# Graph attention, Mamba, GRU-gated graph attention and mixture-of-experts over a batch

A Trainium2 kernel in Tile, and a series of changes to it. Each change is traced through the code, then its result is given.

Weights are loaded once into `const`, and some are folded together through a temporary pool `once` that `stage.close()` releases before `io`, `work` and `small` open. Each batch element is a generator, `element(b)`, that loads `x` and runs `gnn0`, `mamba`, `gnn1` and `moe` on it before storing the result. The driving loop keeps up to `AHEAD` elements under way and calls `next` on each once a round, oldest first, so the code of several elements interleaves. Matrix products and transposes go through eight PSUM banks of the tag `bank`; the scalar, vector and gpsimd engines do the rest in SBUF tiles. Data dependences and slot releases order the instructions: a tile takes a slot of its tag at its first write, and the first writes of one tag keep code order.

## The inputs

The reference program's inputs, by name, type and shape:

~~~text
x: float32 [32, 512, 256]
adj: int32 [32, 512, 512]
L0_gnn_W: float32 [256, 256]
L0_gnn_a: float32 [512]
L0_ffn_W_in: float32 [256, 1160]
L0_ffn_conv_w: float32 [640, 4]
L0_ffn_conv_b: float32 [640]
L0_ffn_dt_bias: float32 [8]
L0_ffn_A_log: float32 [8]
L0_ffn_D: float32 [8]
L0_ffn_norm_w: float32 [512]
L0_ffn_W_out: float32 [512, 256]
L0_ffn_W_lin: float32 [256, 256]
L0_ffn_b_lin: float32 [256]
L1_gnn_W: float32 [256, 256]
L1_gnn_a: float32 [512, 1]
L1_gnn_w_ih: float32 [768, 256]
L1_gnn_w_hh: float32 [768, 256]
L1_gnn_b_ih: float32 [768]
L1_gnn_b_hh: float32 [768]
L1_ffn_sW1: float32 [256, 256]
L1_ffn_sb1: float32 [256]
L1_ffn_sW2: float32 [256, 128]
L1_ffn_sb2: float32 [128]
L1_ffn_sW3: float32 [128, 256]
L1_ffn_sb3: float32 [256]
L1_ffn_eW1: float32 [4, 256, 128]
L1_ffn_eb1: float32 [4, 128]
L1_ffn_eW2: float32 [4, 128, 64]
L1_ffn_eb2: float32 [4, 64]
L1_ffn_eW3: float32 [4, 64, 256]
L1_ffn_eb3: float32 [4, 256]
L1_ffn_gW: float32 [256, 4]
L1_ffn_gb: float32 [4]
~~~

## The kernel

This version passes the check below.

~~~python
from contextlib import ExitStack
import numpy as np
import concourse.bacc as bacc
import concourse.bass as bass
import concourse.tile as tile
from concourse import mybir
from concourse.bass_utils import run_bass_kernel_spmd
from concourse._compat import with_exitstack
F32 = mybir.dt.float32
I32 = mybir.dt.int32
U32 = mybir.dt.uint32
AF = mybir.ActivationFunctionType
ALU = mybir.AluOpType
AX = mybir.AxisListType
P = 128
N = 512
T = N // P
D = 256
KD = D // P
HEADS = 8
NP = HEADS // 2
HD = 64
EPS = 1e-5
LOG1P_TERMS = 7
@with_exitstack
def adj_ffn_kernel(ctx: ExitStack, tc: tile.TileContext, i: dict, out: bass.AP):
    nc = tc.nc
    x_in, adjT_in = i["x"], i["adjT"]
    B = x_in.shape[0]
    const = ctx.enter_context(tc.tile_pool(name="const", bufs=1))
    psum = ctx.enter_context(tc.tile_pool(name="psum", bufs=8, space=bass.MemoryType.PSUM))
    def bank(name):
        return psum.tile([P, 512], F32, tag="bank", name=name)
    def big(name):
        return work.tile([P, T, N], F32, tag="big", name=name, bufs=4)
    def row(name, tag="row", bufs=3):
        return work.tile([P, N], F32, tag=tag, name=name, bufs=bufs)
    stage = ExitStack()
    once = stage.enter_context(tc.tile_pool(name="once", bufs=1))
    ones = const.tile([P, P], F32, name="ones")
    nc.gpsimd.memset(ones, 1.0)
    ident = const.tile([P, P], F32, name="ident")
    le = const.tile([P, P], F32, name="le")
    for t_, op, cm, step in ((ident, ALU.is_equal, 1, -1), (le, ALU.is_ge, -1, 1)):
        nc.gpsimd.affine_select(out=t_, in_=ones, pattern=[[step, P]], compare_op=op, fill=0.0, base=0,
                                channel_multiplier=cm)
    before = const.tile([P, 4, 4], F32, name="before")
    nc.gpsimd.affine_select(out=before, in_=ones[:, :16].rearrange("p (e f) -> p e f", e=4),
                            pattern=[[1, 4], [-1, 4]], compare_op=ALU.is_gt, fill=0.0, base=0,
                            channel_multiplier=0)
    pair_of = const.tile([4, 2, P], F32, name="pair_of")
    nc.vector.tensor_copy(pair_of.rearrange("e j (s g) -> e (j s) g", s=2),
                          ident[0:4, 0:4].unsqueeze(2).to_broadcast([4, 4, HD]))
    heads = const.tile([P, 2, HEADS], F32, name="heads")
    nc.vector.tensor_reduce(heads.rearrange("p u h -> p (u h)"),
                            ident.rearrange("p (c m) -> p m c", c=T)[:, :16, :], AX.X, ALU.add)
    kinds = const.tile([P, 2], F32, name="kinds")
    nc.vector.tensor_reduce(kinds, heads, AX.X, ALU.add)
    head = const.tile([P, HEADS], F32, name="head")
    nc.vector.tensor_add(head, heads[:, 0, :], heads[:, 1, :])
    kind1 = const.tile([P, HD], F32, name="kind1")
    nc.vector.tensor_copy(kind1, kinds[:, 1:].to_broadcast([P, HD]))
    mhalf = const.tile([P, T], F32, name="mhalf")
    nc.gpsimd.memset(mhalf, -0.5)
    def load(name, shape, src, pool=const):
        t_ = pool.tile(shape, F32, name=name)
        nc.sync.dma_start(t_, src)
        return t_
    def kchunks(ap):
        return ap.rearrange("(k p) o -> p k o", p=P)
    def gat_columns(l, w):
        ab = once.tile([P, 2 * D], F32, name="ab", tag="ab")
        nc.sync.dma_start(ab, i[f"L{l}_gnn_a"].partition_broadcast(P))
        w1 = const.tile([P, KD, P], F32, name=f"w1_{l}")
        prod = once.tile([P, D], F32, name="prod", tag="prod")
        cols = once.tile([P, 2, KD], F32, name="cols", tag="cols")
        for k in range(KD):
            for s in range(2):
                nc.vector.scalar_tensor_tensor(prod, w[:, k, :D], 1.0, ab[:, s * D:(s + 1) * D], op0=ALU.mult,
                                               op1=ALU.mult, accum_out=cols[:, s, k:k + 1])
            nc.vector.tensor_copy(w1[:, k, :], cols[:, 0, k:k + 1].to_broadcast([P, P]))
        return w1, cols[:, 1, :]
    we = const.tile([P, KD, D + 1], F32, name="we")
    nc.sync.dma_start(we[:, :, :D], kchunks(i["L0_gnn_W"]))
    w1_0, col = gat_columns(0, we)
    nc.vector.tensor_copy(we[:, :, D:], col.unsqueeze(2))
    scales = const.tile([P, 3], F32, name="scales")
    for n, v in enumerate((0.2, 0.8, -0.8)):
        nc.gpsimd.memset(scales[:, n:n + 1], v)
    win = load("win", [P, KD, 1160], kchunks(i["L0_ffn_W_in"]))
    nc.gpsimd.tensor_scalar(win[:, :, :512], win[:, :, :512], 0.5, 1.0, op0=ALU.mult, op1=ALU.mult)
    cw = load("cw", [P, 5, 4], i["conv_w"])
    nc.vector.tensor_scalar_mul(cw, cw, 0.5)
    cb = load("cb", [P, 5], i["conv_b"])
    nc.vector.tensor_scalar_mul(cb, cb, 0.5)
    dtb = load("dtb", [P, HEADS], i["L0_ffn_dt_bias"].partition_broadcast(P))
    posneg = const.tile([P, 2, HEADS], F32, name="posneg")
    nc.sync.dma_start(posneg[:, 0, :], i["L0_ffn_A_log"].partition_broadcast(P))
    nc.scalar.activation(posneg[:, 0, :], posneg[:, 0, :], AF.Exp)
    nc.vector.tensor_scalar_mul(posneg[:, 1, :], posneg[:, 0, :], -1.0)
    dskip = load("dskip", [P, NP], i["dskip"])
    normw = load("normw", [P, NP], i["norm_w"])
    blin = load("blin", [P, D], i["L0_ffn_b_lin"].partition_broadcast(P))
    woutT = load("woutT", [P, KD, 512], kchunks(i["woutT"]), once)
    wlin = load("wlin", [P, KD, D], kchunks(i["L0_ffn_W_lin"]), once)
    wc = const.tile([P, NP, D], F32, name="wc")
    for j in range(NP):
        ps = bank("ps_wc")
        for k in range(KD):
            nc.tensor.matmul(ps[:, :D], woutT[:, k, j * P:(j + 1) * P], wlin[:, k, :], start=k == 0,
                             stop=k == KD - 1)
        nc.vector.tensor_scalar_mul(wc[:, j, :], ps[:, :D], normw[:, j:j + 1])
    w = load("w", [P, KD, D], kchunks(i["L1_gnn_W"]), once)
    w1_1, col = gat_columns(1, w)
    w2row = const.tile([P, D], F32, name="w2row")
    ps = bank("ps_w2")
    for k in range(KD):
        nc.tensor.transpose(ps[:, k * P:(k + 1) * P], col[:, k:k + 1].to_broadcast([P, P]), ident)
    nc.vector.tensor_copy(w2row, ps[:, :D])
    wT = load("wT", [P, KD, D], kchunks(i["L1_gnn_WT"]), once)
    raw = load("raw", [P, KD, 3 * D], kchunks(i["wihT"]), once)
    wih = const.tile([P, KD, 3 * D], F32, name="wih")
    for m in range(KD):
        for cols in (slice(0, 2 * D), slice(2 * D, 3 * D)):
            ps = bank("ps_wih")
            n = cols.stop - cols.start
            for k in range(KD):
                nc.tensor.matmul(ps[:, :n], wT[:, k, m * P:(m + 1) * P], raw[:, k, cols], start=k == 0,
                                 stop=k == KD - 1)
            nc.vector.tensor_copy(wih[:, m, cols], ps[:, :n])
    whh = load("whh", [P, KD, 3 * D], kchunks(i["whhT"]))
    bih = load("bih", [P, 6], i["b_ih"])
    bhh = load("bhh", [P, 6], i["b_hh"])
    brz = const.tile([P, 4], F32, name="brz")
    nc.vector.tensor_add(brz, bih[:, :4], bhh[:, :4])
    nc.vector.tensor_scalar_mul(brz, brz, 0.5)
    sw1 = load("sw1", [P, KD, 256], kchunks(i["L1_ffn_sW1"]))
    sb1 = load("sb1", [P, 2], i["sb1"])
    sw2 = load("sw2", [P, 2, P], kchunks(i["L1_ffn_sW2"]))
    sb2 = load("sb2", [P, 1], i["sb2"])
    sw3 = load("sw3", [P, D], i["L1_ffn_sW3"])
    ew1 = const.tile([P, KD, 4, P], F32, name="ew1")
    for e in range(4):
        nc.sync.dma_start(ew1[:, :, e, :], kchunks(i["L1_ffn_eW1"][e]))
    eb1 = load("eb1", [P, 4], i["eb1"])
    ew2 = load("ew2", [P, 4, HD], i["L1_ffn_eW2"].rearrange("e f g -> f e g"))
    eb2 = load("eb2", [P, 2], i["eb2"])
    ew3 = load("ew3", [P, 2, D], i["ew3"].rearrange("(j p) o -> p j o", p=P))
    b3 = const.tile([5, D], F32, name="b3")
    nc.sync.dma_start(b3[0:4, :], i["L1_ffn_eb3"])
    nc.sync.dma_start(b3[4:5, :], i["L1_ffn_sb3"].unsqueeze(0))
    gw = load("gw", [P, KD, 4], kchunks(i["L1_ffn_gW"]))
    gb = load("gb", [P, 4], i["L1_ffn_gb"].partition_broadcast(P))
    stage.close()
    io = ctx.enter_context(tc.tile_pool(name="io", bufs=3))
    work = ctx.enter_context(tc.tile_pool(name="work", bufs=1))
    small = ctx.enter_context(tc.tile_pool(name="small", bufs=2))
    def rsqrt(name, v):
        r = small.tile([P, T], F32, name=name)
        nc.vector.tensor_scalar_add(r, v, EPS)
        nc.gpsimd.tensor_tensor(r, r, mhalf, op=ALU.pow)
        return r
    def layernorm(x, xn=None):
        st = small.tile([P, T, 6], F32, name="st")
        mv = small.tile([P, T, 2], F32, name="mv")
        for t in range(T):
            nc.vector.bn_stats(st[:, t, :], x[:, t, :])
            nc.vector.bn_aggr(mv[:, t, :], st[:, t, :])
        r = rsqrt("rstd", mv[:, :, 1])
        if xn is None:
            xn = work.tile([P, T, D], F32, name="xn")
        for t in range(T):
            nc.vector.tensor_scalar(xn[:, t, :D], x[:, t, :], mv[:, t, 0:1], r[:, t:t + 1],
                                    op0=ALU.subtract, op1=ALU.mult)
        xT = work.tile([P, KD, N], F32, name="xT", bufs=3)
        for k in range(KD):
            ps = bank("ps_xT")
            for t in range(T):
                nc.tensor.transpose(ps[:, t * P:(t + 1) * P], xn[:, t, k * P:(k + 1) * P], ident)
            nc.scalar.copy(xT[:, k, :], ps)
        return xT
    def load_adj(b):
        tiles = []
        for j in range(T):
            a_ = work.tile([P, N], I32, name="adj", bufs=4)
            nc.sync.dma_start(a_, adjT_in[b, j * P:(j + 1) * P, :])
            tiles.append(a_)
        return tiles
    def attention(w1, xT, f2, adj):
        f1 = bank("ps_f1")
        for k in range(KD):
            nc.tensor.matmul(f1, w1[:, k, :], xT[:, k, :], start=k == 0, stop=k == KD - 1)
        top = small.tile([P, 1], F32, name="top")
        nc.vector.tensor_reduce(top, f2, AX.X, ALU.max)
        ps = bank("ps_top")
        nc.tensor.transpose(ps[:, :P], top.to_broadcast([P, P]), ident)
        nf = small.tile([P, 1], F32, name="nf")
        nc.vector.tensor_reduce(nf, ps[:, :P], AX.X, ALU.max, negate=True)
        nfs = small.tile([P, 3], F32, name="nfs")
        nc.vector.tensor_scalar_mul(nfs, scales, nf)
        key1 = small.tile([P, T], F32, name="key1")
        nc.scalar.activation(key1, f2, AF.Exp, bias=nf)
        key2 = small.tile([P, T], F32, name="key2")
        nc.scalar.activation(key2, f2, AF.Exp, scale=0.2, bias=nfs[:, 0:1])
        query = work.tile([P, 2, N], F32, name="query")
        for n, scale in enumerate((-0.8, 0.8)):
            q = query[:, n, :]
            nc.scalar.activation(q, f1, AF.Relu, scale=scale, bias=nfs[:, n + 1:n + 2])
            nc.scalar.activation(q, q, AF.Exp, scale=-1.0)
        yield
        pT = big("pT")
        for j in range(T):
            p = pT[:, j, :]
            nc.scalar.activation(p, query[:, 0, :], AF.Identity, scale=key1[:, j:j + 1])
            nc.vector.scalar_tensor_tensor(p, query[:, 1, :], key2[:, j:j + 1], p, op0=ALU.mult, op1=ALU.max)
            nc.vector.scalar_tensor_tensor(p, adj[j], 2.0 ** -120, p, op0=ALU.max, op1=ALU.min)
            yield
        return pT
    def gnn0(x, adj):
        xT = layernorm(x)
        yield
        wh = work.tile([P, T, D + 2], F32, name="wh")
        nc.gpsimd.memset(wh[:, :, D + 1:], 1.0)
        for t in range(T):
            ps = bank("ps_wh")
            for k in range(KD):
                nc.tensor.matmul(ps[:, :D + 1], xT[:, k, t * P:(t + 1) * P], we[:, k, :], start=k == 0,
                                 stop=k == KD - 1)
            nc.scalar.copy(wh[:, t, :D + 1], ps[:, :D + 1])
        f2 = small.tile([P, T], F32, name="f2")
        nc.vector.tensor_copy(f2.unsqueeze(2), wh[:, :, D:D + 1])
        yield
        pT = yield from attention(w1_0, xT, f2, [a_.bitcast(U32) for a_ in adj])
        for t in range(T):
            ps = bank("ps_g0")
            for j in range(T):
                nc.tensor.matmul(ps[:, :D + 2], pT[:, j, t * P:(t + 1) * P], wh[:, j, :], start=j == 0,
                                 stop=j == T - 1)
            rs = small.tile([P, 1], F32, name="rs", bufs=4)
            nc.vector.reciprocal(rs, ps[:, D + 1:D + 2])
            nc.vector.scalar_tensor_tensor(x[:, t, :], ps[:, :D], rs, x[:, t, :], op0=ALU.mult, op1=ALU.add)
            yield
    def mamba(x):
        uT = layernorm(x)
        yield
        nc.gpsimd.tensor_add(x, x, blin.unsqueeze(1).to_broadcast([P, T, D]))
        ps = bank("ps_dt")
        for t in range(T):
            for k in range(KD):
                nc.tensor.matmul(ps[:, t * HEADS:(t + 1) * HEADS], uT[:, k, t * P:(t + 1) * P],
                                 win[:, k, 1152:1160], start=k == 0, stop=k == KD - 1)
        M = T * HEADS
        v = small.tile([P, M], F32, name="v")
        nc.vector.tensor_add(v.rearrange("p (t h) -> p t h", t=T),
                             ps[:, :M].rearrange("p (t h) -> p t h", t=T),
                             dtb.unsqueeze(1).to_broadcast([P, T, HEADS]))
        w = small.tile([P, M], F32, name="w")
        nc.scalar.activation(w, v, AF.Abs)
        nc.scalar.activation(w, w, AF.Exp, scale=-1.0)
        den = small.tile([P, M], F32, name="den")
        nc.vector.tensor_scalar_add(den, w, 2.0)
        nc.vector.reciprocal(den, den)
        nc.vector.tensor_mul(w, w, den)
        w2 = small.tile([P, M], F32, name="w2")
        nc.vector.tensor_mul(w2, w, w)
        pl = small.tile([P, M], F32, name="pl")
        nc.vector.tensor_scalar_mul(pl, w2, 2.0 / (2 * LOG1P_TERMS + 1))
        for n in range(LOG1P_TERMS - 1, -1, -1):
            nc.vector.scalar_tensor_tensor(pl, pl, 2.0 / (2 * n + 1), w2 if n else w, op0=ALU.add, op1=ALU.mult)
        dt = small.tile([P, T, HEADS], F32, name="dt")
        nc.vector.scalar_tensor_tensor(dt.rearrange("p t h -> p (t h)"), v, 0.0, pl, op0=ALU.max, op1=ALU.add)
        dA = small.tile([P, T, 4, HEADS], F32, name="dA")
        nc.gpsimd.memset(dA, 0.0)
        for u in range(2):
            nc.vector.tensor_mul(dA[:, :, u, :], dt, posneg[:, u, :].unsqueeze(1).to_broadcast([P, T, HEADS]))
        xh = big("xh")
        bc = work.tile([P, N], F32, name="bc")
        for c in (4, 0, 1, 2, 3):
            ps = bank("ps_conv")
            for k in range(KD):
                nc.tensor.matmul(ps, win[:, k, 512 + c * P:512 + (c + 1) * P], uT[:, k, :], start=k == 0,
                                 stop=k == KD - 1)
            acc = row("acc", "acc", 2)
            nc.scalar.activation(acc, ps, AF.Identity, scale=cw[:, c, 3:4], bias=cb[:, c:c + 1])
            for s in (1, 2, 3):
                nc.vector.scalar_tensor_tensor(acc[:, s:], ps[:, :N - s], cw[:, c, 3 - s:4 - s], acc[:, s:],
                                               op0=ALU.mult, op1=ALU.add)
            o = bc if c == 4 else xh[:, c, :]
            nc.scalar.activation(o, acc, AF.Tanh)
            nc.vector.scalar_tensor_tensor(o, o, 1.0, acc, op0=ALU.add, op1=ALU.mult)
            yield
        cc = work.tile([P, N], F32, name="cc")
        for s in range(2):
            nc.scalar.copy(cc[s * HD:(s + 1) * HD, :], bc[HD:, :])
        g = work.tile([P, T, P], F32, name="g")
        ps = bank("ps_bc")
        for c in range(T):
            cut = slice(c * P, (c + 1) * P)
            nc.tensor.matmul(ps[:, cut], bc[:HD, cut], cc[:HD, cut], start=True, stop=True)
        nc.vector.tensor_mul(g, ps.rearrange("p (c l) -> p c l", c=T), le.unsqueeze(1).to_broadcast([P, T, P]))
        yield
        ps = bank("ps_E")
        for c in range(T):
            nc.tensor.matmul(ps[32 * c:32 * c + 32, :P], dA[:, c, :, :], le, start=True, stop=True)
        byS = work.tile([P, P], F32, name="byS")
        nc.vector.tensor_scalar(byS, ps[:, :P], kinds[:, 0:1], kinds[:, 1:2], op0=ALU.mult, op1=ALU.add)
        byL = work.tile([P, P], F32, name="byL")
        nc.vector.tensor_scalar(byL, ps[:, :P], kinds[:, 1:2], kinds[:, 0:1], op0=ALU.mult, op1=ALU.add)
        byHL = work.tile([P, HEADS, P], F32, name="byHL")
        nc.vector.tensor_mul(byHL, byL.unsqueeze(1).to_broadcast([P, HEADS, P]),
                             head.unsqueeze(2).to_broadcast([P, HEADS, P]))
        Ls = [work.tile([P, HEADS, P], F32, name="L", bufs=T - 1) for c in range(T)]
        for h0 in (0, 4):
            banks = [bank("ps_seg") for c in range(T)]
            for c, ps in enumerate(banks):
                nc.tensor.matmul(ps, byS[32 * c:32 * c + 32, :], byHL[32 * c:32 * c + 32, h0:h0 + 4, :], start=True,
                                 stop=True)
            for c, ps in enumerate(banks):
                L = Ls[c][:, h0:h0 + 4, :].rearrange("p h l -> p (h l)")
                nc.scalar.activation(L, ps, AF.Relu, scale=-1.0)
                nc.scalar.activation(L, L, AF.Exp, scale=-1.0)
            yield
        ecss = [None]
        banks = [bank("ps_ecs") for c in range(1, T)]
        for c, ps in enumerate(banks, 1):
            for s in range(2):
                nc.tensor.matmul(ps[s * HD:(s + 1) * HD, :], kind1[32 * c:32 * c + 32, :],
                                 byHL[32 * c:32 * c + 32, s::2, :], start=True, stop=True)
        for ps in banks:
            ecs = work.tile([P, NP, P], F32, name="ecs", bufs=T - 1)
            nc.scalar.activation(ecs.rearrange("p j l -> p (j l)"), ps, AF.Exp)
            ecss.append(ecs)
        yield
        sz = big("sz")
        for j in range(NP):
            ps = bank("ps_z")
            for k in range(KD):
                nc.tensor.matmul(ps, win[:, k, j * P:(j + 1) * P], uT[:, k, :], start=k == 0, stop=k == KD - 1)
            nc.scalar.activation(sz[:, j, :], ps, AF.Tanh)
            nc.vector.scalar_tensor_tensor(sz[:, j, :], sz[:, j, :], 1.0, ps, op0=ALU.add, op1=ALU.mult)
            yield
        ss = bank("ps_ss")
        state = None
        for c in range(T):
            cut = slice(c * P, (c + 1) * P)
            L, ecs = Ls[c], ecss[c]
            dec = small.tile([P, HEADS], F32, name="dec")
            nc.vector.tensor_copy(dec, L[:, :, P - 1])
            nc.vector.tensor_mul(L, L, g[:, c, :].unsqueeze(1).to_broadcast([P, HEADS, P]))
            yield
            ps = bank("ps_xt")
            for j in range(NP):
                nc.tensor.transpose(ps[:, j * P:(j + 1) * P], xh[:, j, cut], ident)
            xdt = work.tile([P, HEADS, HD], F32, name="xdt", bufs=2)
            nc.vector.tensor_mul(xdt, ps.rearrange("p (h d) -> p h d", h=HEADS),
                                 dt[:, c, :].unsqueeze(2).to_broadcast([P, HEADS, HD]))
            nc.gpsimd.tensor_mul(xh[:, :, cut], xh[:, :, cut], dskip.unsqueeze(2).to_broadcast([P, NP, P]))
            if c:
                end = small.tile([P, NP, 1], F32, name="end")
                nc.vector.tensor_copy(end, ecs[:, :, P - 1:])
                cs = ecs
                nc.gpsimd.tensor_mul(cs, ecs, cc[:, cut].unsqueeze(1).to_broadcast([P, NP, P]))
            py = bank("ps_y")
            for j in range(NP):
                for s in range(2):
                    nc.tensor.matmul(py[s * HD:(s + 1) * HD, j * P:(j + 1) * P], xdt[:, 2 * j + s, :],
                                     L[:, 2 * j + s, :], start=j == 0, stop=c == 0 and j == NP - 1,
                                     skip_group_check=True)
            if c:
                for j in range(NP):
                    for s in range(2):
                        rows = slice(s * HD, (s + 1) * HD)
                        nc.tensor.matmul(py[rows, j * P:(j + 1) * P], state[rows, j, :], cs[rows, j, :],
                                         start=False, stop=j == NP - 1, skip_group_check=True)
            yield
            if c < T - 1:
                ps = bank("ps_bt")
                nc.tensor.transpose(ps[:, :P], bc[:, cut], ident)
                bt = small.tile([P, HD], F32, name="bt")
                nc.scalar.copy(bt, ps[:, :HD])
                xdd = row("xdd").rearrange("p (h d) -> p h d", h=HEADS)
                nc.gpsimd.tensor_mul(xdd, xdt, dec.unsqueeze(2).to_broadcast([P, HEADS, HD]))
                ps = bank("ps_st")
                for s in range(2):
                    nc.tensor.matmul(ps[s * HD:(s + 1) * HD, :NP * HD], bt, xdd[:, s::2, :], start=True, stop=True)
                new = work.tile([P, NP, HD], F32, name="state", bufs=3)
                pst = ps[:, :NP * HD].rearrange("p (j d) -> p j d", j=NP)
                if c:
                    nc.gpsimd.tensor_mul(new, state, end.to_broadcast([P, NP, HD]))
                    nc.vector.tensor_add(new, new, pst)
                else:
                    nc.scalar.copy(new, pst)
                state = new
            y = xh[:, :, cut]
            nc.vector.tensor_add(y, py.rearrange("p (j l) -> p j l", j=NP), y)
            nc.gpsimd.tensor_mul(y, y, sz[:, :, cut])
            sq = row("sq").rearrange("p (j l) -> p j l", j=NP)
            nc.scalar.activation(sq, y, AF.Square)
            nc.vector.tensor_add(sq[:, :2, :], sq[:, :2, :], sq[:, 2:, :])
            sqs = small.tile([P, P], F32, name="sqs")
            nc.vector.tensor_add(sqs, sq[:, 0, :], sq[:, 1, :])
            nc.tensor.matmul(ss[:, c:c + 1], sqs, ones[:, :1], start=True, stop=True)
            yield
        ms = small.tile([P, T], F32, name="ms")
        nc.vector.tensor_scalar_mul(ms, ss[:, :T], 1.0 / 512)
        r = rsqrt("rms", ms)
        for t in range(T):
            ps = bank("ps_mo")
            for j in range(NP):
                nc.tensor.matmul(ps[:, :D], xh[:, j, t * P:(t + 1) * P], wc[:, j, :], start=j == 0, stop=j == NP - 1)
            nc.vector.scalar_tensor_tensor(x[:, t, :], ps[:, :D], r[:, t:t + 1], x[:, t, :],
                                           op0=ALU.mult, op1=ALU.add)
            yield
    def gnn1(x, adj):
        xn = work.tile([P, T, D + 1], F32, name="xn1")
        nc.gpsimd.memset(xn[:, :, D:], 1.0)
        xT = layernorm(x, xn)
        yield
        f2 = small.tile([P, T], F32, name="f2")
        for t in range(T):
            prod = row("prod")[:, :D]
            nc.vector.scalar_tensor_tensor(prod, xn[:, t, :D], 1.0, w2row, op0=ALU.mult, op1=ALU.mult,
                                           accum_out=f2[:, t:t + 1])
        pT = yield from attention(w1_1, xT, f2, adj)
        for t in range(T):
            cut = slice(t * P, (t + 1) * P)
            ps = bank("ps_g1")
            for j in range(T):
                nc.tensor.matmul(ps[:, :D + 1], pT[:, j, cut], xn[:, j, :], start=j == 0,
                                 stop=j == T - 1)
            rs = small.tile([P, 1], F32, name="rs", bufs=4)
            nc.vector.reciprocal(rs, ps[:, D:D + 1])
            nc.scalar.activation(pT[:, :KD, cut], ps[:, :D].rearrange("p (k f) -> p k f", k=KD), AF.Identity,
                                 scale=rs)
            yield
        go = work.tile([P, KD, N], F32, name="go")
        for k in range(KD):
            ps = bank("ps_go")
            for t in range(T):
                nc.tensor.transpose(ps[:, t * P:(t + 1) * P], pT[:, k, t * P:(t + 1) * P], ident)
            nc.scalar.copy(go[:, k, :], ps)
            yield
        def gate(m):
            g = row("gate", "gate", 3)
            cols = slice(m * P, (m + 1) * P)
            ps = bank("ps_rz")
            for k in range(KD):
                nc.tensor.matmul(ps, whh[:, k, cols], xT[:, k, :], start=k == 0, stop=False)
            for k in range(KD):
                nc.tensor.matmul(ps, wih[:, k, cols], go[:, k, :], start=False, stop=k == KD - 1)
            nc.scalar.activation(g, ps, AF.Tanh, scale=0.5, bias=brz[:, m:m + 1])
            return g
        oT = work.tile([P, KD, N], F32, name="oT")
        for m in range(KD):
            tr = gate(m)
            yield
            cols = slice(2 * D + m * P, 2 * D + (m + 1) * P)
            ph = bank("ps_hn")
            for k in range(KD):
                nc.tensor.matmul(ph, whh[:, k, cols], xT[:, k, :], start=k == 0, stop=k == KD - 1)
            q = oT[:, m, :]
            nc.scalar.activation(q, ph, AF.Identity, bias=bhh[:, 4 + m:5 + m])
            nc.vector.scalar_tensor_tensor(q, tr, 1.0, q, op0=ALU.add, op1=ALU.mult)
            pi = bank("ps_in")
            for k in range(KD):
                nc.tensor.matmul(pi, wih[:, k, cols], go[:, k, :], start=k == 0, stop=k == KD - 1)
            nc.vector.scalar_tensor_tensor(q, q, 0.5, pi, op0=ALU.mult, op1=ALU.add)
            n = tr
            nc.scalar.activation(n, q, AF.Tanh, bias=bih[:, 4 + m:5 + m])
            yield
            tz = gate(2 + m)
            nc.gpsimd.tensor_sub(q, xT[:, m, :], n)
            nc.vector.scalar_tensor_tensor(q, tz, 1.0, q, op0=ALU.add, op1=ALU.mult)
            nc.vector.scalar_tensor_tensor(q, q, 0.5, n, op0=ALU.mult, op1=ALU.add)
            yield
        for t in range(0, T, 2):
            ps = bank("ps_o")
            for a in range(2):
                for m in range(KD):
                    nc.tensor.transpose(ps[:, a * D + m * P:a * D + (m + 1) * P],
                                        oT[:, m, (t + a) * P:(t + a + 1) * P], ident)
            nc.vector.tensor_add(x[:, t:t + 2, :], ps.rearrange("p (a d) -> p a d", a=2), x[:, t:t + 2, :])
            yield
    def moe(x):
        vT = layernorm(x)
        yield
        ps = bank("ps_gate")
        for t in range(T):
            for k in range(KD):
                nc.tensor.matmul(ps[:, t * 4:(t + 1) * 4], vT[:, k, t * P:(t + 1) * P], gw[:, k, :], start=k == 0,
                                 stop=k == KD - 1)
        shape = [P, T, 4]
        lg = small.tile(shape, F32, name="lg")
        nc.vector.tensor_add(lg, ps[:, :4 * T].rearrange("p (t e) -> p t e", t=T),
                             gb.unsqueeze(1).to_broadcast(shape))
        red = small.tile([P, T], F32, name="red")
        def over_sum(v):
            nc.vector.tensor_reduce(red, v, AX.X, ALU.add)
            nc.vector.reciprocal(red, red)
            nc.vector.tensor_mul(v, v, red.unsqueeze(2).to_broadcast(shape))
        nc.vector.tensor_reduce(red, lg, AX.X, ALU.max)
        nc.vector.tensor_sub(lg, lg, red.unsqueeze(2).to_broadcast(shape))
        nc.scalar.activation(lg, lg, AF.Exp)
        over_sum(lg)
        four = [P, T, 4, 4]
        one, other = lg.unsqueeze(3).to_broadcast(four), lg.unsqueeze(2).to_broadcast(four)
        larger = small.tile(four, F32, name="larger")
        nc.vector.tensor_tensor(larger, other, one, op=ALU.is_gt)
        equal = small.tile(four, F32, name="equal")
        nc.vector.tensor_tensor(equal, other, one, op=ALU.is_equal)
        nc.vector.tensor_mul(equal, equal, before.unsqueeze(1).to_broadcast(four))
        nc.vector.tensor_add(larger, larger, equal)
        rank = small.tile(shape, F32, name="rank")
        nc.vector.tensor_reduce(rank, larger, AX.X, ALU.add)
        g5 = small.tile([P, T, 5], F32, name="g5")
        nc.vector.memset(g5[:, :, 4:], 1.0)
        nc.scalar.activation(lg, lg, AF.Exp)
        nc.vector.scalar_tensor_tensor(lg, rank, 1.5, lg, op0=ALU.is_lt, op1=ALU.mult)
        nc.vector.tensor_reduce(red, lg, AX.X, ALU.add)
        nc.vector.reciprocal(red, red)
        nc.vector.tensor_mul(g5[:, :, :4], lg, red.unsqueeze(2).to_broadcast(shape))
        yield
        ps = bank("ps_gT")
        for t in range(T):
            nc.tensor.transpose(ps[:5, t * P:(t + 1) * P], g5[:, t, :], ident)
        gT = work.tile([5, N], F32, name="gT")
        nc.scalar.copy(gT, ps[:5, :])
        def relu(o, ps, b, eng):
            if eng:
                nc.vector.tensor_scalar(o, ps, b, 0.0, op0=ALU.add, op1=ALU.max)
            else:
                nc.scalar.activation(o, ps, AF.Relu, bias=b)
        h1 = [row("h1", "h1", 2) for m in range(2)]
        for m in range(2):
            ps = bank("ps_s1")
            for k in range(KD):
                nc.tensor.matmul(ps, sw1[:, k, m * P:(m + 1) * P], vT[:, k, :], start=k == 0, stop=k == KD - 1)
            relu(h1[m], ps, sb1[:, m:m + 1], m)
            yield
        e1 = [row("e1", "e1", 3) for e in range(4)]
        for e in range(4):
            ps = bank("ps_e1")
            for k in range(KD):
                nc.tensor.matmul(ps, ew1[:, k, e, :], vT[:, k, :], start=k == 0, stop=k == KD - 1)
            relu(e1[e], ps, eb1[:, e:e + 1], e % 2)
            yield
        h2 = h1[0]
        ps = bank("ps_s2")
        for k in range(2):
            nc.tensor.matmul(ps, sw2[:, k, :], h1[k], start=k == 0, stop=k == 1)
        relu(h2, ps, sb2, 0)
        e2 = [e1[0], e1[2]]
        for j in range(2):
            ps = bank("ps_e2")
            for s in range(2):
                nc.tensor.matmul(ps[s * HD:(s + 1) * HD, :], ew2[:, 2 * j + s, :], e1[2 * j + s],
                                 start=True, stop=True)
            relu(e2[j], ps, eb2[:, j:j + 1], 0)
            pg = bank("ps_gb")
            nc.tensor.matmul(pg, pair_of[:, j, :], gT[:4, :], start=True, stop=True)
            nc.vector.tensor_mul(e2[j], e2[j], pg)
            yield
        for t in range(0, T, 2):
            ps = bank("ps_e3")
            for a in range(2):
                tok = slice((t + a) * P, (t + a + 1) * P)
                o = ps[:, a * D:(a + 1) * D]
                nc.tensor.matmul(o, h2[:, tok], sw3, start=True, stop=False)
                for j in range(2):
                    nc.tensor.matmul(o, e2[j][:, tok], ew3[:, j, :], start=False, stop=False)
                nc.tensor.matmul(o, gT[:, tok], b3, start=False, stop=True)
            nc.vector.tensor_add(x[:, t:t + 2, :], ps.rearrange("p (a d) -> p a d", a=2), x[:, t:t + 2, :])
            yield
    def element(b):
        x = io.tile([P, T, D], F32, name="x")
        nc.sync.dma_start(x, x_in[b].rearrange("(t p) d -> p t d", p=P))
        yield from gnn0(x, load_adj(b))
        yield from mamba(x)
        yield from gnn1(x, load_adj(b))
        yield from moe(x)
        nc.sync.dma_start(out[b].rearrange("(t p) d -> p t d", p=P), x)
    STEPS, AHEAD = 72, 3
    under_way, b, wait = [], 0, 0
    while under_way or b < B:
        if b < B and len(under_way) < AHEAD and wait <= 0:
            under_way.append(element(b))
            b, wait = b + 1, STEPS // AHEAD
        wait -= 1
        for part in list(under_way):
            if next(part, part) is part:
                under_way.remove(part)
_AS_THEY_ARE = [
    "x", "L0_gnn_W", "L0_gnn_a", "L0_ffn_W_in", "L0_ffn_dt_bias", "L0_ffn_A_log", "L0_ffn_W_lin",
    "L0_ffn_b_lin", "L1_gnn_W", "L1_ffn_sW1", "L1_ffn_sW2", "L1_ffn_sW3", "L1_ffn_eW1", "L1_ffn_eW2",
    "L1_ffn_eb3", "L1_ffn_sb3", "L1_ffn_gW", "L1_ffn_gb",
]
def kernel(**inputs):
    a = {k: np.asarray(v) for k, v in inputs.items()}
    def by_partition(v):
        return v.reshape(-1, P).T
    arrays = {k: a[k] for k in _AS_THEY_ARE}
    arrays["adjT"] = a["adj"].transpose(0, 2, 1)
    arrays["L1_gnn_WT"] = a["L1_gnn_W"].T
    arrays["L1_gnn_a"] = a["L1_gnn_a"].reshape(-1)
    arrays["conv_w"] = a["L0_ffn_conv_w"].reshape(5, P, 4).transpose(1, 0, 2)
    arrays["conv_b"] = by_partition(a["L0_ffn_conv_b"])
    arrays["dskip"] = by_partition(np.repeat(a["L0_ffn_D"], HD))
    arrays["norm_w"] = by_partition(a["L0_ffn_norm_w"])
    arrays["woutT"] = a["L0_ffn_W_out"].T
    arrays["wihT"] = a["L1_gnn_w_ih"].T
    arrays["whhT"] = a["L1_gnn_w_hh"].T
    arrays["b_ih"] = by_partition(a["L1_gnn_b_ih"])
    arrays["b_hh"] = by_partition(a["L1_gnn_b_hh"])
    arrays["sb1"] = by_partition(a["L1_ffn_sb1"])
    arrays["sb2"] = by_partition(a["L1_ffn_sb2"])
    arrays["eb1"] = by_partition(a["L1_ffn_eb1"])
    arrays["eb2"] = by_partition(a["L1_ffn_eb2"])
    arrays["ew3"] = a["L1_ffn_eW3"].reshape(4 * HD, D)
    nc = bacc.Bacc("TRN2", target_bir_lowering=False, num_devices=1)
    arrays = {f"in_{k}_dram": np.ascontiguousarray(v) for k, v in arrays.items()}
    ins = {
        k[3:-5]: nc.dram_tensor(k, v.shape, mybir.dt.from_np(v.dtype), kind="ExternalInput").ap()
        for k, v in arrays.items()
    }
    out = nc.dram_tensor("out_0_dram", a["x"].shape, F32, kind="ExternalOutput").ap()
    with tile.TileContext(nc) as tc:
        adj_ffn_kernel(tc, ins, out)
    r = run_bass_kernel_spmd(nc, [arrays], core_ids=[0])
    return r.results[0]["out_0_dram"]
~~~

## The check

Each version is built for the chip and then run in the instruction-level simulator with its race detector on. The run must end, and the outputs must be finite and agree with the reference within bounds. A version can fail by a data race (a PSUM bank conflict among them), a semaphore race, a deadlock, NaN or inf, wrong values, a read of memory that it has not written, or a refusal by the build. The simulator fills memory that was never written with NaN and refuses most reads of bytes that still belong to an earlier tile. Tile gives a tile its slot at its first write; tiles of one tag take their slots in the order in which the code first writes them, while other ready work may be reordered; a deadlock over slots is found when the kernel is built.

## Change 1, to the kernel above

~~~diff
--- before.py
+++ after.py
@@ -579,7 +579,7 @@
         yield from gnn1(x, load_adj(b))
         yield from moe(x)
         nc.sync.dma_start(out[b].rearrange("(t p) d -> p t d", p=P), x)
-    STEPS, AHEAD = 72, 3
+    STEPS, AHEAD = 74, 2
     under_way, b, wait = [], 0, 0
     while under_way or b < B:
         if b < B and len(under_way) < AHEAD and wait <= 0:
~~~

The change lowers the number of batch elements under way at once from three to two and starts them 37 rounds apart instead of 24 or 26. Two things are to be checked: whether the slot waits on `adj`, `query` and `big` between one element's `gnn1` and the next one's `gnn0` form no cycle, and whether the driving loop still starts every `element(b)` and runs it to its end.

Count an element's `next` calls from 0: `gnn0` spans calls 0–10, `mamba` 11–40, `gnn1` 41–60, `moe` 61–72, and call 73 returns. The older element A makes call s + 37 in the round where B makes call s, A first. B loads four `adj` tiles in call 0; A loads four more in its call 41, which is B's call 4. The one `query` slot goes to B in call 2 and to A in A's call 42. B's last reads of both come in calls 3–6, and these write `p = pT[:, j, :]` of a tile B first wrote in call 3. They need no new slot and nothing of A's. `big` gives its four slots to A's `xh`, A's `sz`, B's `pT` and A's `pT`; B's `xh` can follow A's `xh`, last read in A's call 40. No circle forms.

`wait` is set to 37 and falls by one a round, so element 1 starts in round 37. Element 0's 74th call, in round 73, makes `next(part, part)` return `part` and removes it. Element 2 starts in round 74, and `under_way or b < B` holds until all have ended.

Verdict: it passes the check.

Result: the version passed the check.

## Change 2, on top of change 1

~~~diff
--- before.py
+++ after.py
@@ -182,7 +182,7 @@
     def load_adj(b):
         tiles = []
         for j in range(T):
-            a_ = work.tile([P, N], I32, name="adj", bufs=4)
+            a_ = work.tile([P, N], I32, name="adj", bufs=6)
             nc.sync.dma_start(a_, adjT_in[b, j * P:(j + 1) * P, :])
             tiles.append(a_)
         return tiles
@@ -202,18 +202,19 @@
         nc.scalar.activation(key1, f2, AF.Exp, bias=nf)
         key2 = small.tile([P, T], F32, name="key2")
         nc.scalar.activation(key2, f2, AF.Exp, scale=0.2, bias=nfs[:, 0:1])
-        query = work.tile([P, 2, N], F32, name="query")
+        query = []
         for n, scale in enumerate((-0.8, 0.8)):
-            q = query[:, n, :]
+            q = work.tile([P, N], F32, name="query", bufs=2)
             nc.scalar.activation(q, f1, AF.Relu, scale=scale, bias=nfs[:, n + 1:n + 2])
             nc.scalar.activation(q, q, AF.Exp, scale=-1.0)
+            query.append(q)
         yield
         pT = big("pT")
         for j in range(T):
-            p = pT[:, j, :]
-            nc.scalar.activation(p, query[:, 0, :], AF.Identity, scale=key1[:, j:j + 1])
-            nc.vector.scalar_tensor_tensor(p, query[:, 1, :], key2[:, j:j + 1], p, op0=ALU.mult, op1=ALU.max)
-            nc.vector.scalar_tensor_tensor(p, adj[j], 2.0 ** -120, p, op0=ALU.max, op1=ALU.min)
+            u = row("u")
+            nc.scalar.activation(u, query[0], AF.Identity, scale=key1[:, j:j + 1])
+            nc.vector.scalar_tensor_tensor(u, query[1], key2[:, j:j + 1], u, op0=ALU.mult, op1=ALU.max)
+            nc.vector.scalar_tensor_tensor(pT[:, j, :], adj[j], 2.0 ** -120, u, op0=ALU.max, op1=ALU.min)
             yield
         return pT
     def gnn0(x, adj):
@@ -280,7 +281,7 @@
             for k in range(KD):
                 nc.tensor.matmul(ps, win[:, k, 512 + c * P:512 + (c + 1) * P], uT[:, k, :], start=k == 0,
                                  stop=k == KD - 1)
-            acc = row("acc", "acc", 2)
+            acc = row("acc")
             nc.scalar.activation(acc, ps, AF.Identity, scale=cw[:, c, 3:4], bias=cb[:, c:c + 1])
             for s in (1, 2, 3):
                 nc.vector.scalar_tensor_tensor(acc[:, s:], ps[:, :N - s], cw[:, c, 3 - s:4 - s], acc[:, s:],
~~~

The change computes scores in a per-block row `u` before writing `pT`, splits `query` into two tiles, moves `acc` to the `row` tag and gives `adj` six slots. Two things are to be checked: whether `work` still fits in SBUF, and whether the first-write order of `u` across interleaved elements forms no cycle with the release of `query`.

`adj` grows by two 2,048-byte slots, 4,096 B per partition. The separate `acc` tag, two slots of 2,048 B, disappears; `query` stays at 4,096 B as two tiles of 2,048, and `u` uses the existing `row` slots. `work` keeps its size, so it still fits.

Starts are 37 rounds apart. Counting `next` calls from 0, element A writes its `gnn1` queries in call 42 and its first `u` in call 43. Element B writes `query` in call 2 and its four `u` tiles in calls 3–6. A's call 43 and B's call 6 share a round, and the older A is traced first.

So in the tag `row`, A's first `u` precedes B's fourth. A's first `u` is written by `nc.scalar.activation(u, query[0], AF.Identity, scale=key1[:, j:j + 1])`, which needs A's `query[0]`. Both `query` slots belong to B, whose tiles are last read for j = 3, into B's fourth `u`. That tile may not be first written before A's first `u`, whatever `row` slots are free. The circle closes, and both elements stop.

Verdict: it deadlocks.

Result: the version deadlocked.

~~~text
DeadlockException: Deadlock detected!
Tile g5_3168 (needed by I-3169, InstMemset from kernel.py::517) is waiting for a slot of tag 'g5' (without tag= or offset=, a tile's tag is its name) of pool 'small' (bufs=2); all of that tag's slots are held by g5_1384, g5_2276.
Tile xn1_1772 (needed by I-1773, InstMemset from kernel.py::417) is waiting for a slot of tag 'xn1' (without tag= or offset=, a tile's tag is its name) of pool 'work' (bufs=1); all of that tag's slots are held by xn1_880.
Tile x_2551 (needed by I-2552, InstDMACopy from kernel.py::577) is waiting for a slot of tag 'x' (without tag= or offset=, a tile's tag is its name) of pool 'io' (bufs=3); all of that tag's slots are held by x_1659, x_232, x_767.
[cut]
~~~

## Change 3, on top of change 1

~~~diff
--- before.py
+++ after.py
@@ -285,9 +285,9 @@
             for s in (1, 2, 3):
                 nc.vector.scalar_tensor_tensor(acc[:, s:], ps[:, :N - s], cw[:, c, 3 - s:4 - s], acc[:, s:],
                                                op0=ALU.mult, op1=ALU.add)
-            o = bc if c == 4 else xh[:, c, :]
-            nc.scalar.activation(o, acc, AF.Tanh)
-            nc.vector.scalar_tensor_tensor(o, o, 1.0, acc, op0=ALU.add, op1=ALU.mult)
+            th = row("th")
+            nc.scalar.activation(th, acc, AF.Tanh)
+            nc.vector.scalar_tensor_tensor(bc if c == 4 else xh[:, c, :], th, 1.0, acc, op0=ALU.add, op1=ALU.mult)
             yield
         cc = work.tile([P, N], F32, name="cc")
         for s in range(2):
@@ -309,16 +309,16 @@
         byHL = work.tile([P, HEADS, P], F32, name="byHL")
         nc.vector.tensor_mul(byHL, byL.unsqueeze(1).to_broadcast([P, HEADS, P]),
                              head.unsqueeze(2).to_broadcast([P, HEADS, P]))
-        Ls = [work.tile([P, HEADS, P], F32, name="L", bufs=T - 1) for c in range(T)]
+        Ls = [work.tile([P, HEADS, P], F32, name="L", bufs=T) for c in range(T)]
         for h0 in (0, 4):
             banks = [bank("ps_seg") for c in range(T)]
             for c, ps in enumerate(banks):
                 nc.tensor.matmul(ps, byS[32 * c:32 * c + 32, :], byHL[32 * c:32 * c + 32, h0:h0 + 4, :], start=True,
                                  stop=True)
             for c, ps in enumerate(banks):
-                L = Ls[c][:, h0:h0 + 4, :].rearrange("p h l -> p (h l)")
-                nc.scalar.activation(L, ps, AF.Relu, scale=-1.0)
-                nc.scalar.activation(L, L, AF.Exp, scale=-1.0)
+                v = row("v")
+                nc.scalar.activation(v, ps, AF.Relu, scale=-1.0)
+                nc.scalar.activation(Ls[c][:, h0:h0 + 4, :].rearrange("p h l -> p (h l)"), v, AF.Exp, scale=-1.0)
             yield
         ecss = [None]
         banks = [bank("ps_ecs") for c in range(1, T)]
~~~

The change puts the convolution's tanh and the decay's relu into new `row` tiles, `th` and `v`, and gives `L` a fourth slot. Two things are to be checked: whether the additional `L` slot fits in SBUF beside all the other pools, and whether `th`, `v`, `xdd`, `sq` and `prod` can take the three `row` slots in code order without a circular wait.

An `L` tile, `[P, HEADS, P]` in F32, takes 8 × 128 × 4 = 4,096 B per partition, and `bufs=T` adds one; `th` and `v` reuse the three `row` slots. With tiles rounded to 32 B, `const` holds 47,776 B, `io` 12,288 B, and `work` rises from 143,424 to 147,520 B. Together that is 207,584 B. The Trainium skill's page "SBUF — State Buffer" gives about 208 KiB usable per partition, 212,992 B, which leaves at most 5,408 B. The last pool, `small`, needs 6,720 B. It does not fit, and `once` is already closed, so nothing more is returned.

In `row`, `th` is last read by the operation that writes `bc` or `xh[:, c, :]`, `v` by the `Exp` into `Ls[c]`, `xdd` by the `ps_st` matmul and `sq` by the add into `sqs`; `prod` has no reader. None of these first-writes another `row` tile, and the previous element's `L` tiles are read out 20 rounds earlier. The row order is free of circles; the build stops at `small`.

Verdict: the build refuses it.

Result: the version was refused by the build.

~~~text
ValueError: Not enough space for pool "small" with 6.5625 kb per partition, max_allocated=0 in MemoryType.SB. There was 5.125 kb per partition left
  Pool allocated at kernel.py:157
  line 627, in kernel: adj_ffn_kernel(tc, ins, out)
~~~

## Change 4, to the kernel above

~~~diff
--- before.py
+++ after.py
@@ -182,7 +182,7 @@
     def load_adj(b):
         tiles = []
         for j in range(T):
-            a_ = work.tile([P, N], I32, name="adj", bufs=4)
+            a_ = work.tile([P, N], I32, name="adj", bufs=6)
             nc.sync.dma_start(a_, adjT_in[b, j * P:(j + 1) * P, :])
             tiles.append(a_)
         return tiles
@@ -202,18 +202,19 @@
         nc.scalar.activation(key1, f2, AF.Exp, bias=nf)
         key2 = small.tile([P, T], F32, name="key2")
         nc.scalar.activation(key2, f2, AF.Exp, scale=0.2, bias=nfs[:, 0:1])
-        query = work.tile([P, 2, N], F32, name="query")
+        query = []
         for n, scale in enumerate((-0.8, 0.8)):
-            q = query[:, n, :]
+            q = work.tile([P, N], F32, name="query", bufs=2)
             nc.scalar.activation(q, f1, AF.Relu, scale=scale, bias=nfs[:, n + 1:n + 2])
             nc.scalar.activation(q, q, AF.Exp, scale=-1.0)
+            query.append(q)
         yield
         pT = big("pT")
         for j in range(T):
-            p = pT[:, j, :]
-            nc.scalar.activation(p, query[:, 0, :], AF.Identity, scale=key1[:, j:j + 1])
-            nc.vector.scalar_tensor_tensor(p, query[:, 1, :], key2[:, j:j + 1], p, op0=ALU.mult, op1=ALU.max)
-            nc.vector.scalar_tensor_tensor(p, adj[j], 2.0 ** -120, p, op0=ALU.max, op1=ALU.min)
+            u = row("u")
+            nc.scalar.activation(u, query[0], AF.Identity, scale=key1[:, j:j + 1])
+            nc.vector.scalar_tensor_tensor(u, query[1], key2[:, j:j + 1], u, op0=ALU.mult, op1=ALU.max)
+            nc.vector.scalar_tensor_tensor(pT[:, j, :], adj[j], 2.0 ** -120, u, op0=ALU.max, op1=ALU.min)
             yield
         return pT
     def gnn0(x, adj):
@@ -280,7 +281,7 @@
             for k in range(KD):
                 nc.tensor.matmul(ps, win[:, k, 512 + c * P:512 + (c + 1) * P], uT[:, k, :], start=k == 0,
                                  stop=k == KD - 1)
-            acc = row("acc", "acc", 2)
+            acc = row("acc")
             nc.scalar.activation(acc, ps, AF.Identity, scale=cw[:, c, 3:4], bias=cb[:, c:c + 1])
             for s in (1, 2, 3):
                 nc.vector.scalar_tensor_tensor(acc[:, s:], ps[:, :N - s], cw[:, c, 3 - s:4 - s], acc[:, s:],
~~~

With three elements under way, the change computes scores in a row `u`, splits `query` into two tiles, moves `acc` to the `row` tag and gives `adj` six slots. Two things are to be checked: whether the code-order first writes of `u` and the release of `query` form no cycle between elements, and whether `work` with the larger `adj` fits in SBUF.

`wait` is set to 72 // 3 = 24, and an element makes 74 calls of `next`, so a start comes 24 rounds after the last, or 26 when the list is full. Elements under way are therefore 24, 26, 48 or 50 rounds apart. Counting from 0, `query` is written in calls 2 and 42 and the `u` tiles in calls 3–6 and 43–46. At a distance of 24 or 26, the younger element's first four `u` tiles are traced by the older one's call 32, before its call 42. At 48 or 50, the younger starts after the older one's call 46. So every read of the earlier `query` tiles, with its `u`, precedes the next pair in code order. `acc`, in calls 12–16, is last read by writes to `bc` or `xh`, which take no `row` slot. `xdd`, `sq` and `prod`, like `u` and `acc`, are last used in the call that first writes them. So the waits for `query` and `row` slots point backwards.

`adj` gains 2 × 2,048 B per partition, the removed `acc` tag returns 2 × 2,048 B, and two `query` tiles of 2,048 B replace one of 4,096. `work` stays at 143,424 B, so all pools together keep the size that already fits.

Verdict: it passes the check.

Result: the version passed the check.
